# A change to a kernel

A Trainium2 kernel in raw Bass. Each change is traced through the code before it is run; then its result is given, and at the end why.

## The inputs

From the reference program:

~~~python
kernel_name = 'mk_metaformer_d2_conv_nhwc256_r4_c0e1d2'
~~~

The reference program's inputs, by name, type and shape:

~~~text
x: float32 [32, 16, 16, 64]
L0_conv_w1: float32 [3, 3, 64, 64]
L0_conv_b1: float32 [64]
L0_conv_w2: float32 [3, 3, 64, 64]
L0_conv_b2: float32 [64]
L0_ffn_router_w: float32 [8, 64]
L0_ffn_w1: float32 [8, 64, 64]
L0_ffn_b1: float32 [8, 64]
L0_ffn_w2: float32 [8, 64, 64]
L0_ffn_b2: float32 [8, 64]
L1_conv_Wd: float32 [8, 64, 64]
L1_conv_Wc: float32 [64, 512]
L1_conv_bc: float32 [64]
L1_ffn_Wr: float32 [64, 8]
L1_ffn_br: float32 [8]
L1_ffn_W1: float32 [8, 64, 64]
L1_ffn_b1: float32 [8, 64]
L1_ffn_g1: float32 [8, 64]
L1_ffn_be1: float32 [8, 64]
L1_ffn_m1: float32 [8, 64]
L1_ffn_v1: float32 [8, 64]
L1_ffn_W2: float32 [8, 64, 64]
L1_ffn_b2: float32 [8, 64]
L1_ffn_g2: float32 [8, 64]
L1_ffn_be2: float32 [8, 64]
L1_ffn_m2: float32 [8, 64]
L1_ffn_v2: float32 [8, 64]
L1_ffn_Wo: float32 [8, 64, 64]
L1_ffn_bo: float32 [8, 64]
~~~

## The kernel

This version passes the check below. Parts that the changes do not touch are left out, as marked.

~~~python
from contextlib import ExitStack
import concourse.bass as bass
from concourse import mybir
ALU = mybir.AluOpType
ACT = mybir.ActivationFunctionType
AX = mybir.AxisListType
F32 = mybir.dt.float32
F32R = mybir.dt.float32r
P = 128
B, H, W, C = 32, 16, 16, 64
E = 8
T = 4
NP = B // 2
KP = E // 2
CH = P * T
NB = NP // 2
T2 = 2 * T
NG = 4
GP = NP // NG
# ... lines 20 to 33 left out
def wait(eng, sem, value):
    if isinstance(value, int) and value <= 0:
        return
    eng.wait_ge(sem, value)
# ... lines 38 to 41 left out
def metaformer_kernel(nc, a, out):
    ctx = ExitStack()
    with ctx:
        def sb(name, shape, dt=F32):
            return ctx.enter_context(nc.sbuf_tensor(name, shape, dt))
# ... lines 47 to 50 left out
        pair = [ctx.enter_context(nc.psum_tensor(f"pair{i}", [P, 2, 512], F32)) for i in range(4)]
        bank = [pair[i // 2][:, i % 2, :] for i in range(8)]
# ... lines 53 to 58 left out
        spread = [xs_ffn[:, :, :].rearrange("p e n -> p (e n)").rearrange("p (e i n) -> p e i n", e=E, i=2),
                  hid[:, :, :, :, :].rearrange("p a b c n -> p (a b c n)").rearrange("p (e i n) -> p e i n", e=E, i=2)]
        ident = sb("ident", [P, P])
# ... lines 62 to 66 left out
        rank = sb("rank", [P, T2 * E])
# ... lines 68 to 70 left out
        cols = sb("cols", [P, NROWS])
        gw1 = sb("gw1", [P, C])
        gw2 = sb("gw2", [P, C])
# ... lines 74 to 80 stand in the diff
        wdT = sb("wdT", [C, 8, 2, C])
        wcT = sb("wcT", [C, 8, C])
        vconv = sb("vconv", [P, 8, C])
# ... lines 84 to 113 left out
        g1 = sb("g1", [P, NP])
        g2 = sb("g2", [P, NP])
        gspread = sb("gspread", [P, NP, C])
# ... lines 117 to 131 stand in the diff
        ln_sum = sb("ln_sum", [P, 2, 2, T2])
        ln_var = sb("ln_var", [P, 2, 2, T2])
        ln_rstd = sb("ln_rstd", [P, 2, 2, T2])
        ln_c = sb("ln_c", [P, 2, 2, T2, C])
        ln_x = sb("ln_x", [P, 2, 2, T2, C])
        xT_flat = xT[:, :, :, :].rearrange("p g c n -> p (g c n)")
        ln_sq = [xT_flat[:, T2 * (C + 1) * st:T2 * (C + 1) * (st + 1)].rearrange("p (t c) -> p t c", c=C + 1) for st in range(2)]
        fsum = sb("fsum", [P, T2, C])
# ... lines 140 to 149 left out
        S = sem
        x_in = [S(f"x_in{g}") for g in range(NG)]
        x_first = [S(f"x_first{half}") for half in range(2)]
        w_gate, w_moe, w_conv, w_ffn, w_vec = S("w_gate"), S("w_moe"), S("w_conv"), S("w_ffn"), S("w_vec")
# ... lines 154 to 157 left out
        own_zero = S("own_zero")
# ... lines 159 to 210 left out
        tok_T = S("tok_T")
        tok_T_copied = S("tok_T_copied")
        logits_done = S("logits_done")
# ... lines 214 to 222 stand in the diff
        hidden_scaled = S("hidden_scaled")
        second_done = S("second_done")
        moe_y_copied = S("moe_y_copied")
# ... lines 226 to 262 left out
        o_dram = out.rearrange("b h w c -> (b h w c)").rearrange("(i p n) -> p i n", p=P, n=T * C)
        def blk(t, b):
            return t[:, bass.ds(2 * b, 2), :].rearrange("p i (t c) -> p (i t) c", c=C)
# ... lines 266 to 271 stand in the diff
            return slice(GP * g, GP * (g + 1))
        def state(g, n):
            return bank[g][:, 0:GP * (C + 1)].rearrange("p (i c) -> p i c", c=C + 1)[:, :, 0:n]
        block = ctx.enter_context(nc.Block())
        @block.sync
        def _(sp):
            for half in range(2):
                first = slice(GP // 2 * half, GP // 2 * (half + 1))
                sp.dma_start(x[:, first, :], x_dram[:, first, :]).then_inc(x_first[half], 16)
            for g in range(1, NG):
                sp.dma_start(x[:, GP * g:GP * (g + 1), :], x_dram[:, GP * g:GP * (g + 1), :]).then_inc(x_in[g], 16)
            sp.wait_ge(zeroed, 2)
            for name in VECS:
                sp.dma_start(vec_rows[ROW[name]:ROW[name] + KP, :],
                             a[name].rearrange("(k two) h -> k (two h)", two=2)).then_inc(w_vec, 16)
            for half in range(2):
                s = slice(C * half, C * (half + 1))
                sp.dma_start(vec_rows[ROW_GB1:ROW_GB1 + 1, s], a["L0_conv_b1"].rearrange("(a c) -> a c", a=1)).then_inc(w_vec, 16)
                sp.dma_start(vec_rows[ROW_GB2:ROW_GB2 + 1, s], a["L0_conv_b2"].rearrange("(a c) -> a c", a=1)).then_inc(w_vec, 16)
                sp.dma_start(vec_rows[ROW_ROUTER:ROW_B1, s], a["L0_ffn_router_w"]).then_inc(w_vec, 16)
                sp.dma_start(vec_rows[ROW_B1:NROWS, s], a["L0_ffn_b1"]).then_inc(w_vec, 16)
                sp.dma_start(vec_rows[ROW_BC:ROW_BC + 1, s], a["L1_conv_bc"].rearrange("(a c) -> a c", a=1)).then_inc(w_vec, 16)
            for half in range(2):
                s = slice(C * half, C * (half + 1))
                sp.dma_start(wd[s, :, :], a["L1_conv_Wd"].rearrange("(k two) c e -> two c k e", two=2)[half]).then_inc(w_conv, 16)
            sp.dma_start(wc[:, :, :], a["L1_conv_Wc"].rearrange("o (d e) -> o d e", d=8)).then_inc(w_conv, 16)
            for half in range(2):
                s = slice(C * half, C * (half + 1))
                sp.dma_start(gw1[s, :], a["L0_conv_w1"][1, 1]).then_inc(w_gate, 16)
                sp.dma_start(gw2[s, :], a["L0_conv_w2"][1, 1]).then_inc(w_gate, 16)
            for half in range(2):
                s = slice(C * half, C * (half + 1))
                sp.dma_start(w1f[s, :].rearrange("p (e h) -> p e h", e=E), a["L0_ffn_w1"].rearrange("e c h -> c e h")).then_inc(w_moe, 16)
# ... lines 305 to 312 stand in the diff
                sp.dma_start(f2[s, :, :], a["L1_ffn_W2"].rearrange("(k two) h o -> two h k o", two=2)[half]).then_inc(w_ffn, 16)
                sp.dma_start(fo[s, :, :], a["L1_ffn_Wo"].rearrange("(k two) h c -> two h k c", two=2)[half]).then_inc(w_ffn, 16)
                sp.dma_start(fo2[s, :, :], a["L1_ffn_Wo"].rearrange("e h c -> h e c")).then_inc(w_ffn, 16)
            for part in range(2):
                sp.dma_start(bo[E * part:E * (part + 1), :], a["L1_ffn_bo"]).then_inc(w_ffn, 16)
# ... lines 318 to 328 stand in the diff
                                     rep(c_dram.ap()[b, th, 2 * k:2 * k + 2].rearrange("(a e) n -> a (e n)", a=1), 0, C)).then_inc(c_spread[k], 16)
            for b in range(NB):
                sp.wait_ge(ffn_added, b + 1)
                sp.dma_start(o_dram[:, 2 * b:2 * b + 2, :], x[:, 2 * b:2 * b + 2, :]).then_inc(stored, 16)
            sp.wait_ge(stored, 16 * NB)
        R_U16, R_FEAT, R_FEATT, R_LOG, R_MAX, R_SUB, R_SUM, R_REC, R_W, R_WH, R_WL, R_CTAB = range(1, 13)
        W_GATE, W_VEC, W_MOE, W_CONV, W_FFN = 64, 16 * (len(VECS) + 10), 16 * 12, 48, 16 * 12
        def pair_of(product, n):
            if product == "layer1":
                at = 2 * n - 1 + max(0, (n - 3) // 4) if n else 0
            elif product == "layer2":
# ... lines 340 to 342 left out
            return pair[(3, 1, 0)[at % 3]]
        @block.gpsimd
        def _(pool):
# ... lines 346 to 349 left out
            g.memset(b2m[:, :, :], 0.0).then_inc(zeroed, 1)
            g.memset(ident[:, :], 0.0).then_inc(consts, 1)
# ... lines 352 to 355 left out
            for e in range(E):
                g.memset(rank[:, :].rearrange("p (h e r) -> p h e r", h=2, e=E)[:, :, e, :], float(E - e)).then_inc(consts, 1)
# ... lines 358 to 365 left out
            fill(ident[:, :], 1.0, 0, [[-1, P]]).then_inc(consts, 1)
            n = 18
            for tile, value, step in ((half_ident, 0.5, (0, -C)), (half_mean, 1.0 / B, (0, -C, C))):
                for base in step:
                    pool.wait_ge(consts, n)
                    fill(tile[:, :], value, base, [[-1, tile.shape[1]]]).then_inc(consts, 1)
                    n += 1
            for base in (0, -E):
                pool.wait_ge(consts, n)
                fill(sel_f[:, :, :].rearrange("p k (u h) -> p k u h", u=2), 1.0, base, [[-2, KP], [-1, 2], [0, C]]).then_inc(consts, 1)
# ... lines 376 to 480 left out
            def ln_scale(st, b):
                pool.wait_ge(ln_var_ready[st], b + 1)
                wait(pool, ln_normed[st], b - 1)
                g.tensor_tensor(ln_rstd[:, st, b % 2, :], ln_var[:, st, b % 2, :], neg_half[:, 0:T2], ALU.pow).then_inc(ln_rstd_ready[st], 1)
            def ffn_normed(b):
# ... lines 486 to 489 left out
                g.tensor_tensor(ln_x[:, 1, b % 2].rearrange("p (t i) c -> p t i c", i=2), xc_, rs_, ALU.mult).then_inc(ln_normed[1], 1)
                if b < NB - 2:
                    pool.wait_ge(ln_normed[1], b + 1)
                    g.tensor_tensor(fsum[:, :, :], fsum[:, :, :], ln_x[:, 1, b % 2], ALU.add).then_inc(batch_sum, 1)
# ... lines 494 to 507 left out
            with g.Fori(0, NB) as b:
                g.tensor_tensor(x[:, bass.ds(2 * b, 2), :], x[:, bass.ds(2 * b, 2), :], ct, ALU.add).then_inc(const_added, 1)
        @block.vector
        def _(dve):
            v = nc.vector
            def over(col, n, c=C):
# ... lines 514 to 519 stand in the diff
                if first == 0:
                    dve.wait_ge(x_in[gr] if gr else x_first[0], 16)
                    wait(dve, tok_mean_var, gr - 1)
                xg = x[:, group(gr), :].rearrange("p i (t c) -> p (i t) c", c=C)
                for t in range(first, last):
# ... lines 525 to 527 left out
            def tok_aggr(gr):
# ... lines 529 to 535 left out
                v.tensor_scalar(quarter_var[:, gr % 2, :], mv2[:, gr % 2, :, 1], EPS_C, 0.25, ALU.add, ALU.mult).then_inc(tok_quarter_var, 1)
            def tok_chain(gr, first=0):
# ... lines 538 to 540 left out
                tok_stats(gr + 1, first, first + 1)
                dve.wait_ge(tok_inv_std, gr + 1)
                v.tensor_tensor(var_over[:, u, :], quarter_var[:, u, :], inv_std[:, u, :], ALU.mult).then_inc(tok_var_over, 1)
                tok_stats(gr + 1, first + 1, first + 2)
                dve.wait_ge(tok_var_over, gr + 1)
                v.tensor_tensor(twice_std[:, u, :], var_over[:, u, :], half_std[:, u, :], ALU.add).then_inc(tok_twice_std, 1)
# ... lines 547 to 553 left out
                v.scalar_tensor_tensor(out=tok_bias[:, u, :], in0=mv2[:, u, :, 0], scalar=-1.0, in1=tok_rstd[:, u, :],
                                       op0=ALU.mult, op1=ALU.mult).then_inc(tok_bias_ready, 1)
                v.scalar_tensor_tensor(out=share_1[:, u, :], in0=mv2[:, u, :, 1], scalar=float(C), in1=tok_rstd[:, u, :],
                                       op0=ALU.mult, op1=ALU.mult).then_inc(tok_share_1, 1)
# ... lines 558 to 560 left out
                v.tensor_tensor(share[:, u, :], share_1[:, u, :], tok_rstd[:, u, :], ALU.mult).then_inc(tok_share, 1)
# ... lines 562 to 585 left out
            def apply_third(gr):
                gs = group(gr)
                dve.wait_ge(third_vec, gr + 1)
                v.scalar_tensor_tensor(out=cvec[:, gs], in0=bank[gr][:, COL_THIRD:COL_THIRD + GP], scalar=-THIRD[ROUNDS], in1=Qm[:, gs, C],
                                       op0=ALU.mult, op1=ALU.add).then_inc(third_applied, 1)
            def apply_fourth(gr):
                gs = group(gr)
                dve.wait_ge(fourth_vec, gr + 1)
                v.scalar_tensor_tensor(out=yh[:, gs], in0=bank[gr][:, COL_FOURTH:COL_FOURTH + GP], scalar=-THIRD[ROUNDS + 1], in1=Qm[:, gs, C],
                                       op0=ALU.mult, op1=ALU.add).then_inc(y_terms, 1)
                dve.wait_ge(y_terms, gr + 1)
                dve.wait_ge(root_trace, gr + 1)
                v.tensor_tensor(yv[:, gs], yh[:, gs], root[:, gs], ALU.mult).then_inc(y_ready, 1)
            def gate_rows(gr):
                gs = group(gr)
                dve.wait_ge(conv2_tanh, gr + 1)
                v.scalar_tensor_tensor(out=gspread[:, gs, :], in0=over(g2[:, gs], GP), scalar=1.0,
                                       in1=rep(half_ident[:, :].rearrange("p (o c) -> p o c", o=1), 1, GP),
                                       op0=ALU.add, op1=ALU.mult).then_inc(gate_rows_ready, 1)
            def moe_stat(b, t):
                if b >= NB:
                    return
                if t == 0:
                    wait(dve, x1_ready, b)
                    wait(dve, moe_mean_var, b)
                v.bn_stats(stats[:, t, :], blk(x, b)[:, t, :]).then_inc(moe_slot_stats, 1)
            def moe_aggr(b):
                dve.wait_ge(moe_slot_stats, T2 * (b + 1))
                wait(dve, moe_var_eps, b)
                wait(dve, moe_centred, b)
                for t in range(T2):
                    last = v.bn_aggr(mv[:, t, :], stats[:, t, :])
                last.then_inc(moe_mean_var, 1)
            def moe_stats(b):
                for t in range(T2):
                    moe_stat(b, t)
                moe_aggr(b)
            def moe_sub(b):
                dve.wait_ge(moe_mean_var, b + 1)
                wait(dve, moe_normed, b)
                v.tensor_tensor(xc[:, :, :], blk(x, b), over(mv[:, 0:T2, 0], T2), ALU.subtract).then_inc(moe_centred, 1)
            def moe_mult(b):
                u = b % 2
                dve.wait_ge(moe_rstd_ready, b + 1)
                dve.wait_ge(moe_centred, b + 1)
                wait(dve, moe_residual, b - 1)
# ... lines 632 to 704 stand in the diff
                else:
                    dve.wait_ge(moe_added, b + 1)
                v.tensor_reduce(ln_sum[:, st, b % 2, :], blk(x, b), AX.X, ALU.add).then_inc(ln_summed[st], 1)
# ... lines 708 to 710 left out
                v.scalar_tensor_tensor(out=ln_c[:, st, b % 2], in0=over(ln_sum[:, st, b % 2, :], T2), scalar=-1.0 / C, in1=blk(x, b),
                                       op0=ALU.mult, op1=ALU.add).then_inc(ln_centred[st], 1)
            def ln_vars(st, b):
# ... lines 714 to 716 left out
                v.tensor_reduce(ln_var[:, st, b % 2, :], ln_sq[st], AX.X, ALU.add).then_inc(ln_var_ready[st], 1)
            def ln_mult(st, b):
# ... lines 719 to 722 left out
                v.tensor_tensor(ln_x[:, st, b % 2].rearrange("p (t i) c -> p t i c", i=2), xc_, rs_,
                                ALU.mult).then_inc(ln_last_normed if st else ln_normed[0], 1)
            def mix_add(b):
                dve.wait_ge(mix_back_done, b + 1)
                xb = x[:, 2 * b:2 * b + 2, :].rearrange("p i n -> p (i n)")
                v.tensor_tensor(xb, xb, bank[7], ALU.add).then_inc(mix_added, 1)
            def scale_f2():
                dve.wait_ge(s2_spread, 1)
                dve.wait_ge(w_ffn, W_FFN)
                for j in range(2):
                    s2 = bank[6][halves(j), :].rearrange("p (k n) -> p k n", n=P)[:, :, halves(j)]
                    v.tensor_tensor(f2[halves(j), :, :], f2[halves(j), :, :], s2, ALU.mult).then_inc(f2_scaled, 1)
            def bias_columns():
                dve.wait_ge(bn_step, 11)
                dve.wait_ge(own_zero, 1)
                for half in range(2):
                    flat = b2sel[halves(half), :, :, :].rearrange("p k s e -> p (k s e)")
                    step = 2 * E + 2
                    for part in range(2):
                        first = E * part + half
                        v.tensor_copy(flat[:, first:first + (KP - 1) * step + 1:step], bn2[halves(half), 1, :]).then_inc(b2_sel, 1)
            def shift_columns():
                for half in range(2):
                    for two in range(2):
                        v.tensor_copy(neg_shift2[halves(half), :, two], bn2[halves(two), 2, :]).then_inc(neg_shift_dup, 1)
# ... lines 748 to 813 left out
            for t in range(T2):
                moe_stat(1, t)
# ... lines 816 to 818 left out
            take_p(3, 1)
            moe_sub(1)
# ... lines 821 to 872 stand in the diff
            ln_vars(0, 2)
            for b in range(NB + 1):
# ... lines 875 to 889 left out
            rstep(R_U16, v.tensor_tensor(u16[:, :], bank[4][0:2 * E, 0:C], bo[:, :], ALU.add))
# ... lines 891 to 944 left out
        def _(act_e):
# ... lines 946 to 958 left out
            def rows_copy(gr):
                wait(act_e, gram_done, gr - 1)
                for c in range(2):
                    act_e.wait_ge(rows_T, 2 * gr + c + 1)
                    s.activation(xT[:, gr % 2, c, :], bank[4 + c][:, :], ACT.Copy).then_inc(rows_T_copied, 1)
# ... lines 964 to 967 left out
            def gate_tanh(gr):
                act_e.wait_ge(conv2_done, gr + 1)
                act_e.wait_ge(cols_ready, 2)
                s.activation(g2[:, group(gr)], bank[gr][:, COL_C2:COL_C2 + GP], ACT.Tanh, scale=0.5, bias=half_gb2[:, 0:1]).then_inc(conv2_tanh, 1)
            def gate_out(gr):
                act_e.wait_ge(gate_in_psum, gr + 1)
                s.activation(gate[:, group(gr), :].rearrange("p i c -> p (i c)"), bank[4 + gr % 2][:, 0:GP * C], ACT.Copy).then_inc(gate_ready, 1)
# ... lines 975 to 982 left out
            s.activation(cols[:, :], bank[7][:, 0:NROWS], ACT.Copy).then_inc(cols_ready, 1)
            act_e.wait_ge(cols_ready, 1)
            s.activation(half_gb2[:, :], cols[:, ROW_GB2:ROW_GB2 + 1], ACT.Copy, scale=0.5).then_inc(cols_ready, 1)
# ... lines 986 to 988 left out
            s.activation(wdT[:, :, 0, :], bank[6][0:C, :].rearrange("p (d c) -> p d c", d=8), ACT.Copy).then_inc(conv_wTs, 1)
            rows_copy(2)
            tok_norm(3)
            s.activation(wdT[:, :, 1, :], bank[6][0:C, :].rearrange("p (d c) -> p d c", d=8), ACT.Copy).then_inc(conv_wTs, 1)
            rows_copy(3)
            act_e.wait_ge(conv_wT, 2)
            s.activation(wcT[:, :, :].rearrange("p d c -> p (d c)"), bank[7][0:C, :], ACT.Copy).then_inc(conv_wTs, 1)
            act_e.wait_ge(consts_v, 2)
            for i in range(2):
                s.activation(router[halves(i), i, :], cols[halves(i), ROW_ROUTER:ROW_B1], ACT.Copy).then_inc(router_ready, 1)
            act_e.wait_ge(consts, 24)
            s.activation(sel[:, :, :], sel_f[:, :, :], ACT.Copy).then_inc(w_hi, 1)
# ... lines 1001 to 1005 left out
            gate_out(1)
            act_e.wait_ge(conv_v, 1)
# ... lines 1008 to 1032 stand in the diff
            def ln_square(st, b):
                act_e.wait_ge(ln_centred[st], b + 1)
                wait(act_e, ln_var_ready[st], b)
                s.activation(ln_sq[st][:, :, 0:C], ln_c[:, st, b % 2], ACT.Square, scale=0.125).then_inc(ln_squared[st], 1)
            def mix_pad(b):
# ... lines 1038 to 1040 left out
                for j in range(2):
                    dst = xp[:, b % 2, 1:H + 1, j, 1:W + 1].rearrange("p r (w t) -> p r w t", t=T)
                    last = s.activation(dst, src[:, j], ACT.Copy)
                last.then_inc(mix_padded, 1)
            def mix_bias(b):
                act_e.wait_ge(conv_done, b + 1)
                wait(act_e, mix_back_done, b - 1)
                for i in range(2):
                    src = pair[2 * (b % 2)][:, i, 0:2 * P].rearrange("p (r j q u) -> p u j r q", r=H, j=2, u=2)
# ... lines 1050 to 1053 left out
            def ffn_in(b):
                act_e.wait_ge(ffn_T, b + 1)
                s.activation(xs_ffn[:, b, :], bank[2 + b % 2][:, :], ACT.Copy).then_inc(ffn_T_copied, 1)
            evac_x(0)
            evac_x(1)
            tanh(0)
            c_copy(0)
            gelu(0, 0)
            gate_relu(2)
            gate_relu(3)
            gate_tanh(2)
# ... lines 1065 to 1090 stand in the diff
            ln_square(0, 2)
            for b in range(NB + 3):
                if b + 1 < NB:
# ... lines 1094 to 1104 left out
            def first_relu(n):
# ... lines 1106 to 1108 left out
                s.activation(hid1[:, n % 2, :, :], pair_of("layer1", n)[:, :, :], ACT.Relu, scale=bn1[:, 0, k:k + 1],
                             bias=bn1[:, 1, k:k + 1]).then_inc(layer1_relu, 1)
            def evac_f(b):
                act_e.wait_ge(layer3_done, KP * (b + 1))
                wait(act_e, ffn_y_back, b)
                s.activation(yTf[:, :, :], pair[2][:, :, 0:2 * P], ACT.Copy).then_inc(ffn_y_copied, 1)
# ... lines 1115 to 1120 left out
            s.activation(wT[:, :], bank[1][0:2 * E, :], ACT.Copy).then_inc(rt_scalar, 1)
            for i in range(2):
                act_e.wait_ge(rt_spread, 2 * i + 2)
                s.activation(wspread[:, 2 * i + 1].rearrange("p u t n -> p (u t n)"), bank[5][:, :], ACT.Copy).then_inc(rt_copied_scalar, 1)
# ... lines 1125 to 1130 left out
        def _(pe):
# ... lines 1132 to 1264 left out
            def moe_x(b):
                pe.wait_ge(moe_normed, b + 1)
                wait(pe, tok_T_copied, b)
                wait(pe, moe_added, b - 3)
                for j in range(T):
                    last = t.transpose(bank[6][:, P * j:P * (j + 1)], xnb[:, b % 2, 2 * j:2 * j + 2, :].rearrange("p i c -> p (i c)"), ident[:, :])
                last.then_inc(tok_T, 1)
            def moe_logits(b):
                pe.wait_ge(tok_T_copied, b + 1)
                wait(pe, c_copied, b)
                o = bank[7][:, 0:T2 * E].rearrange("p (h e i u) -> p h u i e", h=2, e=E, i=2)
                for j in range(T):
# ... lines 1277 to 1322 stand in the diff
                for j in range(T):
                    last = t.transpose(o[:, j], yTs[:, P * j:P * (j + 1)], ident[:, :])
                last.then_inc(moe_y_back, 1)
            def mix_x(b):
# ... lines 1327 to 1330 left out
                for j in range(T):
                    last = t.transpose(bank[6][:, P * j:P * (j + 1)], ln_x[:, 0, b % 2, 2 * j:2 * j + 2, :].rearrange("p i c -> p (i c)"), ident[:, :])
                last.then_inc(mix_T, 1)
            def ffn_x(b):
# ... lines 1335 to 1340 left out
                for j in range(T):
                    last = t.transpose(o[:, j], ln_x[:, 1, b % 2, 2 * j:2 * j + 2, :].rearrange("p i c -> p (i c)"), ident[:, :])
# ... lines 1343 to 1374 left out
            moe_logits(0)
            cube(2, 2)
            cube(3, 2)
            moe_x(1)
# ... lines 1379 to 1382 left out
            pe.wait_ge(w_moe, W_MOE)
# ... lines 1384 to 1387 left out
            moe_c(0)
            moe_logits(1)
# ... lines 1390 to 1392 left out
            gate_conv2(3)
            gate_spread(2)
            gate_spread(3)
# ... lines 1396 to 1426 stand in the diff
                if b < NB:
                    mix_conv(b)
                if b >= 1:
# ... lines 1430 to 1437 left out
            def ffn1(n):
# ... lines 1439 to 1443 left out
                elif n > KP and k == 3:
# ... lines 1445 to 1568 left out
~~~

## The check

Each version is built for the chip and then run in the instruction-level simulator with its race detector on. The run must end, and the outputs must be finite and agree with the reference within bounds. A version can fail by a data race, a semaphore race, a deadlock, NaN or inf, wrong values, a read of memory that it has not written, or a refusal by the build. The simulator fills memory that was never written with NaN and refuses most reads of bytes that still belong to an earlier tile.

## Change 1, to the kernel above

~~~diff
--- before.py
+++ after.py
@@ -74,7 +74,7 @@
         half_gb2 = sb("half_gb2", [P, 1])
         w1f = sb("w1f", [P, E * C])
         w2 = sb("w2", [P, E, C])
-        b2m = sb("b2m", [T2 * E, T2, C])
+        b2m = sb("b2m", [P, T, C])
         router = sb("router", [P, 2, E])
         wd = sb("wd", [P, 4, C])
         wc = sb("wc", [C, 8, C])
@@ -117,15 +117,15 @@
         xc = sb("xc", [P, T2, C])
         xnb = sb("xnb", [P, 2, T2, C])
         xs = sb("xs", [P, 3, CH])
-        scaled = sb("scaled", [P, 2, 2, 2, 2 * P])
+        scaled = sb("scaled", [P, 3, 2, 2, 2 * P])
         yTs = sb("yTs", [P, CH])
         yTf = sb("yTf", [P, 2, 2 * P])
         one1 = sb("one1", [P, T2 * E])
         m12 = sb("m12", [P, 6, T2])
         tmp, raw1, one2, diff = (bank[7][:, T2 * E * n:T2 * E * (n + 1)] for n in range(4, 8))
         both = sb("both", [P, T2 * E])
-        cw = sb("cw", [P, T2 * E])
-        cT = sb("cT", [T2 * E, 2, P])
+        cw = sb("cw", [P, 2, C])
+        cT = sb("cT", [P, 2, P])
         c_dram = nc.dram_tensor("c_dram", [NB, 2, E, CH], F32)
         xp = sb("xp", [P, 2, PADH, 2, PADW])
         cvs = sb("cvs", [P, 2, 2, 2, P])
@@ -214,9 +214,8 @@
         route_step = S("route_step")
         route_tanh = S("route_tanh")
         c_T = S("c_T")
-        bias_in = S("bias_in")
         c_copied = S("c_copied")
-        c_written = S("c_written")
+        c_written = [S(f"c_written{h}") for h in range(2)]
         c_spread = [S(f"c_spread{k}") for k in range(KP)]
         hidden_done = S("hidden_done")
         hidden_gelu = S("hidden_gelu")
@@ -266,6 +265,7 @@
         COL_TRACE, COL_THIRD, COL_FOURTH, COL_C1, COL_C2 = 272, 288, 292, 296, 300
         SCALAR_SLOTS = 10
         THIRD = [2.25 ** k / 3.0 for k in range(ROUNDS + 2)]
+        ROUTE = 16
         def halves(j):
             return slice(C * j, C * (j + 1))
         def group(g):
@@ -305,8 +305,8 @@
                 sp.dma_start(w2[s, :, :], a["L0_ffn_w2"].rearrange("e h c -> h e c")).then_inc(w_moe, 16)
             for th in range(2):
                 for it in range(T):
-                    first = T * E * th + it
-                    sp.dma_start(b2m[first:first + T * (E - 1) + 1:T, T * th + it, :], a["L0_ffn_b2"]).then_inc(w_moe, 16)
+                    first = C * th + it
+                    sp.dma_start(b2m[first:first + T * (E - 1) + 1:T, it, :], a["L0_ffn_b2"]).then_inc(w_moe, 16)
             for half in range(2):
                 s = slice(C * half, C * (half + 1))
                 sp.dma_start(f1f[s, :].rearrange("p (e h) -> p e h", e=E), a["L1_ffn_W1"].rearrange("e c h -> c e h")).then_inc(w_ffn, 16)
@@ -318,11 +318,9 @@
             sp.dma_start(wr[:, :], a["L1_ffn_Wr"]).then_inc(w_ffn, 16)
             sp.dma_start(br[:, :], rep(a["L1_ffn_br"].rearrange("(a e) -> a e", a=1), 0, P)).then_inc(w_ffn, 16)
             for b in range(NB):
-                sp.wait_ge(c_copied, b + 1)
-                sp.dma_start(c_dram.ap()[b].rearrange("h e (r n) -> (h e r) n", r=T), cT[:, b % 2, :]).then_inc(c_written, 16)
-                sp.wait_ge(c_written, 16 * (b + 1))
+                sp.wait_ge(c_written[b % 2], 32 * (b // 2 + 1))
                 for k in range(KP):
-                    wait(sp, hidden_scaled, KP * (b - 2) + k + 1)
+                    wait(sp, hidden_scaled, 2 * (KP * (b - 2) + k + 1))
                     wait(sp, c_spread[k], 32 * b)
                     for th in range(2):
                         sp.dma_start(spread[b % 2][halves(th), 2 * k:2 * k + 2, :, :].rearrange("p e i n -> p (e i n)"),
@@ -514,6 +512,7 @@
                 return rep(col.rearrange("p (n o) -> p n o", o=1), 2, c)
             v.memset(Pm[:, :, C:C + 1], 1.0).then_inc(ones_set, 1)
             v.memset(b2sel[:, :, :, :], 0.0).then_inc(own_zero, 1)
+            v.memset(cw[:, :, :], 0.0).then_inc(own_zero, 1)
             def tok_stats(gr, first, last):
                 if gr >= NG:
                     return
@@ -632,73 +631,77 @@
                 wait(dve, tok_T, b - 1)
                 v.tensor_tensor(xnb[:, u].rearrange("p (t i) c -> p t i c", i=2), xc[:, :, :].rearrange("p (i t) c -> p t i c", i=2),
                                 rep(rstd[:, 0:T2].rearrange("p (i t o) -> p t i o", i=2, o=1), 3, C), ALU.mult).then_inc(moe_normed, 1)
-            ROUTE = 16
-            def route(b, part, ahead=NB):
-                base = ROUTE * b
+            def route(b, n):
                 lg = bank[7][:, 0:T2 * E]
                 mx = lambda i: m12[:, i, :]
                 by_e = lambda flat: flat.rearrange("p (h e r) -> p h r e", h=2, e=E)
                 bc = lambda col: rep(col.rearrange("p (h r o) -> p h r o", h=2, o=1), 3, E)
+                weights = cw[:, :, 0:T * E]
                 TT = v.tensor_tensor
-                def step(n, after):
-                    dve.wait_ge(route_step, base + after)
-                if part == 0:
+                if n == 1:
                     dve.wait_ge(logits_done, b + 1)
-                    v.tensor_reduce(mx(0), by_e(lg), AX.X, ALU.max).then_inc(route_step, 1)
-                    moe_stat(ahead, 0)
-                    step(2, 1)
-                    TT(by_e(raw1), by_e(lg), bc(mx(0)), ALU.is_equal).then_inc(route_step, 1)
-                    moe_stat(ahead, 1)
-                    step(3, 2)
-                    TT(raw1, raw1, rank[:, :], ALU.mult).then_inc(route_step, 1)
-                    moe_stat(ahead, 2)
-                    step(4, 3)
-                    v.tensor_reduce(mx(2), by_e(raw1), AX.X, ALU.max).then_inc(route_step, 1)
-                    moe_stat(ahead, 3)
-                    step(5, 4)
-                    TT(by_e(one1[:, :]), by_e(raw1), bc(mx(2)), ALU.is_equal).then_inc(route_step, 1)
-                    moe_stat(ahead, 4)
-                    step(6, 5)
-                    v.scalar_tensor_tensor(out=tmp, in0=one1[:, :], scalar=-3.0e38, in1=lg, op0=ALU.mult, op1=ALU.add).then_inc(route_step, 1)
-                    moe_stat(ahead, 5)
-                    step(7, 6)
-                    v.tensor_reduce(mx(1), by_e(tmp), AX.X, ALU.max).then_inc(route_step, 1)
-                    step(8, 7)
+                else:
+                    dve.wait_ge(route_step, ROUTE * b + (7 if n == 9 else 12 if n == 14 else n - 1))
+                if n == 8:
                     wait(dve, route_tanh, b)
-                    TT(mx(4), mx(1), mx(0), ALU.subtract).then_inc(route_step, 1)
-                    TT(by_e(one2), by_e(tmp), bc(mx(1)), ALU.is_equal).then_inc(route_step, 1)
-                if part == 1:
-                    step(10, 9)
-                    TT(one2, one2, rank[:, :], ALU.mult).then_inc(route_step, 1)
-                    moe_stat(ahead, 6)
-                    step(11, 10)
-                    v.tensor_reduce(mx(3), by_e(one2), AX.X, ALU.max).then_inc(route_step, 1)
-                    moe_stat(ahead, 7)
-                    step(12, 11)
-                    TT(by_e(one2), by_e(one2), bc(mx(3)), ALU.is_equal).then_inc(route_step, 1)
-                    step(13, 12)
-                    TT(diff, one2, one1[:, :], ALU.subtract).then_inc(route_step, 1)
-                    TT(both[:, :], one1[:, :], one2, ALU.add).then_inc(route_step, 1)
-                if part == 2:
+                if n == 15:
                     dve.wait_ge(route_tanh, b + 1)
-                    step(15, 14)
-                    TT(by_e(diff), by_e(diff), bc(mx(5)), ALU.mult).then_inc(route_step, 1)
-                    step(16, 15)
+                if n == 16:
                     wait(dve, c_T, b)
-                    TT(cw[:, :], diff, both[:, :], ALU.add).then_inc(route_step, 1)
+                    dve.wait_ge(own_zero, 2)
+                if n == 1:
+                    op = v.tensor_reduce(mx(0), by_e(lg), AX.X, ALU.max)
+                elif n == 2:
+                    op = TT(by_e(raw1), by_e(lg), bc(mx(0)), ALU.is_equal)
+                elif n == 3:
+                    op = TT(raw1, raw1, rank[:, :], ALU.mult)
+                elif n == 4:
+                    op = v.tensor_reduce(mx(2), by_e(raw1), AX.X, ALU.max)
+                elif n == 5:
+                    op = TT(by_e(one1[:, :]), by_e(raw1), bc(mx(2)), ALU.is_equal)
+                elif n == 6:
+                    op = v.scalar_tensor_tensor(out=tmp, in0=one1[:, :], scalar=-3.0e38, in1=lg, op0=ALU.mult, op1=ALU.add)
+                elif n == 7:
+                    op = v.tensor_reduce(mx(1), by_e(tmp), AX.X, ALU.max)
+                elif n == 8:
+                    op = TT(mx(4), mx(1), mx(0), ALU.subtract)
+                elif n == 9:
+                    op = TT(by_e(one2), by_e(tmp), bc(mx(1)), ALU.is_equal)
+                elif n == 10:
+                    op = TT(one2, one2, rank[:, :], ALU.mult)
+                elif n == 11:
+                    op = v.tensor_reduce(mx(3), by_e(one2), AX.X, ALU.max)
+                elif n == 12:
+                    op = TT(by_e(one2), by_e(one2), bc(mx(3)), ALU.is_equal)
+                elif n == 13:
+                    op = TT(diff, one2, one1[:, :], ALU.subtract)
+                elif n == 14:
+                    op = TT(both[:, :], one1[:, :], one2, ALU.add)
+                elif n == 15:
+                    op = TT(by_e(diff), by_e(diff), bc(mx(5)), ALU.mult)
+                else:
+                    op = TT(weights, diff.rearrange("p (h q) -> p h q", h=2), both[:, :].rearrange("p (h q) -> p h q", h=2), ALU.add)
+                op.then_inc(route_step, 1)
+            def route_alone(b, first, last, ahead=NB):
+                for n in range(first, last + 1):
+                    route(b, n)
+                    if n <= 6:
+                        moe_stat(ahead, n - 1)
+                    elif n in (10, 11):
+                        moe_stat(ahead, n - 4)
             def moe_add(b):
                 dve.wait_ge(moe_y_back, b + 1)
                 dve.wait_ge(moe_residual, b + 1)
                 xb = x[:, 2 * b:2 * b + 2, :].rearrange("p i n -> p (i n)")
                 v.tensor_tensor(xb, xb, bank[7 if b == NB - 1 else 6], ALU.add).then_inc(moe_added, 1)
-            def moe_scale(b, k):
+            def moe_scale(b, k, u):
                 N = KP * b + k
-                dve.wait_ge(c_spread[k], 32 * (b + 1))
-                dve.wait_ge(hidden_gelu, 2 * N + 2)
-                wait(dve, second_done, N - 1)
-                v.tensor_tensor(scaled[:, N % 2].rearrange("p u i n -> p i u n"),
-                                pair[N % 2][:, :, :].rearrange("p i (u n) -> p i u n", u=2),
-                                spread[b % 2][:, 2 * k:2 * k + 2, :, :].rearrange("p u i n -> p i u n"), ALU.mult).then_inc(hidden_scaled, 1)
+                if u == 0:
+                    dve.wait_ge(c_spread[k], 32 * (b + 1))
+                dve.wait_ge(hidden_gelu, 2 * N + u + 1)
+                wait(dve, second_done, N - 2)
+                v.tensor_tensor(scaled[:, N % 3, u], pair[N % 2][:, :, 2 * P * u:2 * P * (u + 1)],
+                                spread[b % 2][:, 2 * k + u, :, :], ALU.mult).then_inc(hidden_scaled, 1)
             def ln_start(st, b):
                 if st:
                     dve.wait_ge(mix_added, b + 1)
@@ -821,52 +824,74 @@
             take_q(2, 2)
             take_q(3, 2)
             moe_mult(1)
-            route(0, 0, 2)
+            route_alone(0, 1, 9, 2)
             take_p(2, 2)
             take_p(3, 2)
-            route(0, 1, 2)
+            route_alone(0, 10, 14, 2)
             take_q(2, 3)
             take_q(3, 3)
-            route(0, 2)
+            route_alone(0, 15, 16)
             apply_third(2)
             apply_third(3)
             moe_aggr(2)
             apply_fourth(2)
             apply_fourth(3)
-            route(1, 0, 3)
+            route_alone(1, 1, 9, 3)
             gate_rows(2)
             gate_rows(3)
-            route(1, 1, 3)
+            route_alone(1, 10, 14, 3)
             moe_aggr(3)
+            route_alone(1, 15, 16)
             for b in range(NB - 1):
-                if b == 0:
-                    route(1, 2)
-                moe_scale(b, 0)
-                if b:
-                    route(b + 1, 2)
-                moe_scale(b, 1)
+                more = b + 2 < NB
+                def steps(first, last):
+                    if more:
+                        for n in range(first, last + 1):
+                            route(b + 2, n)
+                moe_scale(b, 0, 0)
+                moe_scale(b, 0, 1)
+                moe_scale(b, 1, 0)
+                moe_scale(b, 1, 1)
                 if b == NB - 2:
                     ln_start(0, 0)
-                moe_scale(b, 2)
+                for n in range(1, 5):
+                    steps(n, n)
+                    moe_stat(b + 4, n - 1)
+                steps(5, 5)
+                moe_scale(b, 2, 0)
+                steps(6, 6)
+                moe_stat(b + 4, 4)
+                steps(7, 7)
+                moe_scale(b, 2, 1)
+                steps(8, 9)
+                moe_stat(b + 4, 5)
+                steps(10, 10)
                 if b:
                     moe_add(b - 1)
-                if b + 2 < NB:
-                    route(b + 2, 0, b + 4)
-                moe_scale(b, 3)
-                if b + 2 < NB:
-                    route(b + 2, 1, b + 4)
+                steps(11, 11)
+                moe_scale(b, 3, 0)
+                steps(12, 12)
+                moe_stat(b + 4, 6)
+                moe_stat(b + 4, 7)
+                steps(13, 14)
+                moe_scale(b, 3, 1)
+                steps(15, 16)
                 if b + 4 < NB:
                     moe_aggr(b + 4)
             b = NB - 1
-            moe_scale(b, 0)
+            moe_scale(b, 0, 0)
+            moe_scale(b, 0, 1)
             ln_vars(0, 0)
-            moe_scale(b, 1)
+            moe_scale(b, 1, 0)
+            moe_scale(b, 1, 1)
             ln_start(0, 1)
             ln_mult(0, 0)
-            moe_scale(b, 2)
+            moe_scale(b, 2, 0)
+            moe_scale(b, 2, 1)
             moe_add(b - 1)
             ln_vars(0, 1)
-            moe_scale(b, 3)
+            moe_scale(b, 3, 0)
+            moe_scale(b, 3, 1)
             ln_start(0, 2)
             ln_mult(0, 1)
             moe_add(b)
@@ -1008,25 +1033,29 @@
             s.activation(vconv[:, :, :], bank[7][:, :].rearrange("p (d o) -> p d o", d=8), ACT.Copy).then_inc(conv_vs, 1)
             def evac_x(b):
                 act_e.wait_ge(tok_T, b + 1)
-                wait(act_e, hidden_done, KP * (b - 2))
+                wait(act_e, hidden_done, 2 * KP * (b - 2))
                 s.activation(xs[:, b % 3, :], bank[6], ACT.Copy).then_inc(tok_T_copied, 1)
             def tanh(b):
-                act_e.wait_ge(route_step, 16 * b + 8)
-                wait(act_e, route_step, 16 * (b - 1) + 15)
+                act_e.wait_ge(route_step, ROUTE * b + 8)
+                wait(act_e, route_step, ROUTE * (b - 1) + 15)
                 s.activation(m12[:, 5, :], m12[:, 4, :], ACT.Tanh, scale=0.5).then_inc(route_tanh, 1)
             def c_copy(b):
                 act_e.wait_ge(c_T, b + 1)
-                wait(act_e, c_written, 16 * (b - 1))
+                wait(act_e, c_written[b % 2], 32 * (b // 2))
                 wait(act_e, second_done, KP * (b - 2) + 1)
-                s.activation(cT[:, b % 2, :], bank[7][0:T2 * E, P:2 * P], ACT.Copy, scale=0.5).then_inc(c_copied, 1)
+                s.activation(cT[:, b % 2, :], bank[7][:, P:2 * P], ACT.Copy, scale=0.5).then_inc(c_copied, 1)
+                act_e.wait_ge(c_copied, b + 1)
+                for th in range(2):
+                    act_e.dma_start(c_dram.ap()[b, th].rearrange("e (r n) -> (e r) n", r=T),
+                                    cT[C * th:C * th + T * E, b % 2, :]).then_inc(c_written[b % 2], 16)
             def evac_y(b):
                 act_e.wait_ge(second_done, KP * (b + 1))
                 wait(act_e, moe_y_back, b)
                 s.activation(yTs[:, :].rearrange("p (h n) -> p h n", h=2), pair[2][:, :, 0:2 * P], ACT.Copy).then_inc(moe_y_copied, 1)
             def gelu(b, k):
                 N = KP * b + k
-                act_e.wait_ge(hidden_done, N + 1)
                 for u in range(2):
+                    act_e.wait_ge(hidden_done, 2 * N + u + 1)
                     h = pair[N % 2][:, :, 2 * P * u:2 * P * (u + 1)]
                     e = ROW_B1 + 2 * k + u
                     s.activation(h, h, ACT.Gelu, bias=cols[:, e:e + 1]).then_inc(hidden_gelu, 1)
@@ -1065,26 +1094,28 @@
             gate_tanh(3)
             gate_out(2)
             gate_out(3)
+            tanh(1)
+            evac_x(2)
             for b in range(NB):
                 if b:
+                    if b + 2 < NB:
+                        evac_x(b + 2)
                     gelu(b, 0)
-                if b == 0:
-                    tanh(1)
-                if b + 2 < NB:
-                    evac_x(b + 2)
+                    if b + 1 < NB:
+                        c_copy(b + 1)
                 if b == NB - 1:
                     ln_square(0, 0)
                 gelu(b, 1)
                 if b:
                     evac_y(b - 1)
-                if b + 1 < NB:
-                    c_copy(b + 1)
+                else:
+                    c_copy(1)
                 gelu(b, 2)
                 if b == NB - 1:
                     ln_square(0, 1)
-                gelu(b, 3)
                 if b + 2 < NB:
                     tanh(b + 2)
+                gelu(b, 3)
             act_e.wait_ge(consts_v, 1)
             mix_pad(0)
             evac_y(NB - 1)
@@ -1277,46 +1308,42 @@
                     last = t.matmul(o[:, j // 2, j % 2], xs[:, b % 3, P * j:P * (j + 1)], router[:, :, :], start=True, stop=True)
                 last.then_inc(logits_done, 1)
             def moe_c(b):
-                pe.wait_ge(route_step, 16 * (b + 1))
-                t.transpose(bank[7][0:T2 * E, P:2 * P], cw[:, :], ident[:, :]).then_inc(c_T, 1)
+                pe.wait_ge(route_step, ROUTE * (b + 1))
+                t.transpose(bank[7][:, P:2 * P], cw[:, :, :].rearrange("p h q -> p (h q)"), ident[:, :]).then_inc(c_T, 1)
             def moe_first(b, k):
                 N = KP * b + k
-                wait(pe, hidden_scaled, N - 1)
                 if k == 0:
                     pe.wait_ge(tok_T_copied, b + 1)
                 for u in range(2):
                     e = 2 * k + u
+                    wait(pe, hidden_scaled, 2 * (N - 2) + u + 1)
                     for i in range(2):
                         for th in range(2):
                             last = t.matmul(pair[N % 2][halves(th), i, 2 * P * u:2 * P * (u + 1)], w1f[halves(i), C * e:C * (e + 1)],
                                             xs[halves(i), b % 3, 2 * P * th:2 * P * (th + 1)], start=True, stop=True)
-                last.then_inc(hidden_done, 1)
+                    last.then_inc(hidden_done, 1)
             def moe_bias(b):
                 wait(pe, moe_y_copied, b)
                 pe.wait_ge(c_copied, b + 1)
-                for th in (1, 0):
-                    for u in range(2):
+                for u in range(2):
+                    for th in range(2):
                         for i in range(2):
-                            last = t.matmul(pair[2][halves(i), th, P * u:P * (u + 1)], b2m[:, 4 * th + 2 * i + u, :], cT[:, b % 2, :],
-                                            start=(u == 0), stop=False)
-                    if th:
-                        last.then_inc(bias_in, 1)
+                            t.matmul(pair[2][halves(i), th, P * u:P * (u + 1)], b2m[halves(th), 2 * i + u, :], cT[halves(th), b % 2, :],
+                                     start=(u == 0), stop=False)
             def moe_second(b, k):
                 N = KP * b + k
                 if k == 0:
                     moe_bias(b)
-                pe.wait_ge(hidden_scaled, N + 1)
                 for u in range(2):
+                    pe.wait_ge(hidden_scaled, 2 * N + u + 1)
                     for th in range(2):
-                        if k == 0 and u == 0 and th:
-                            pe.wait_ge(bias_in, b + 1)
                         for i in range(2):
-                            last = t.matmul(pair[2][halves(i), th, 0:2 * P], w2[halves(th), 2 * k + u, :], scaled[halves(th), N % 2, u, i, :],
+                            last = t.matmul(pair[2][halves(i), th, 0:2 * P], w2[halves(th), 2 * k + u, :], scaled[halves(th), N % 3, u, i, :],
                                             start=False, stop=(k == KP - 1 and u == 1))
                 last.then_inc(second_done, 1)
             def moe_back(b):
                 pe.wait_ge(moe_y_copied, b + 1)
-                wait(pe, tok_T_copied, min(b + 3, NB))
+                wait(pe, tok_T_copied, min(b + 4, NB))
                 if b == NB - 1:
                     pe.wait_ge(c_copied, NB)
                 o = bank[7 if b == NB - 1 else 6].rearrange("p (i t c) -> p t i c", i=2, t=T)
@@ -1396,31 +1423,33 @@
             pe.wait_ge(conv2_tanh, 4)
             moe_first(0, 1)
             pe.wait_ge(gate_ready, 4)
+            moe_x(2)
+            moe_c(1)
+            moe_logits(2)
             for b in range(NB):
                 if b:
                     moe_first(b, 0)
+                    if b + 1 < NB:
+                        moe_c(b + 1)
                     moe_second(b - 1, 2)
-                if b + 2 < NB:
-                    moe_x(b + 2)
-                if b:
                     moe_first(b, 1)
                     moe_second(b - 1, 3)
-                if b + 1 < NB:
-                    moe_c(b + 1)
+                    if b + 2 < NB:
+                        moe_logits(b + 2)
                 moe_first(b, 2)
                 moe_second(b, 0)
                 if b:
                     moe_back(b - 1)
-                if b + 2 < NB:
-                    moe_logits(b + 2)
                 moe_first(b, 3)
                 moe_second(b, 1)
+                if b + 3 < NB:
+                    moe_x(b + 3)
             mix_x(0)
             moe_second(NB - 1, 2)
             moe_second(NB - 1, 3)
             moe_back(NB - 1)
             pe.wait_ge(hidden_gelu, 8 * NB)
-            pe.wait_ge(hidden_scaled, KP * NB)
+            pe.wait_ge(hidden_scaled, 2 * KP * NB)
             for b in range(NB + 1):
                 if b + 1 < NB:
                     mix_x(b + 1)
~~~

### Trace

1. Hunks in order.
- `b2m` becomes [128, 4, 64]; `scaled` gets 3 slots; `cw` becomes [128, 2, 64]; `cT` becomes [128, 2, 128].
- `bias_in` is removed; `c_written` splits into two semaphores; `ROUTE` moves outward.
- The `b2m` loads go to partitions `64*th+it`, step 4.
- SP loses the `c_dram` write; its `hidden_scaled` wait doubles.
- VectorE memsets `cw`, a second `own_zero` increment.
- `route` is split into steps; `moe_scale` runs per `u`; VectorE is reordered.
- ScalarE: the `evac_x` wait doubles, `c_copy` issues the `c_dram` DMAs, `gelu` waits per `u`, order changes.
- TensorE: `moe_first` waits and increments per `u`, `moe_bias` uses partition halves, `moe_back` waits `b + 4`, order changes.

2. PSUM map. `pair[i]` is [128, 2, 512] fp32, so `pair[i][:, j, :]` is bank `2i+j`, 2 KiB per partition. Hidden step N uses `pair[N % 2]`. The index `i` picks the bank, and `u` picks columns `256u:256(u+1)` inside both banks. So `u = 0` and `u = 1` share the same two banks. The matmuls write `halves(th)` for `th` 0 and 1, which covers all four quadrants.

3. `hidden_done`, first trip N = 0. `moe_first` now runs `last.then_inc(hidden_done, 1)` inside the `u` loop, so the count is 1 after the four `u = 0` matmuls. `gelu(0, 0)` waits `hidden_done >= 2*0+0+1 = 1`, then reads and writes `pair[0][:, :, 0:256]`, banks 0 and 1, all partitions. TensorE goes on to `u = 1`, whose wait value is `2*(0-2)+1+1 = -2`, skipped by `wait`. Those matmuls write `pair[0][.., i, 256:512]`, banks 0 and 1 again. Does anything order the ScalarE access against them? The matmuls wait on nothing from ScalarE's Gelu. The first Gelu waits only for count 1. Before the change it waited `N + 1`, incremented after all eight matmuls. The Trainium skill, "PSUM — Partial Sum Buffer", states that two engines on one bank and quadrant at once raise a collision even on disjoint columns, and that guarding must be by bank and quadrant, not by address. ScalarE and TensorE are unordered on banks 0 and 1 at N = 0.

4. Middle and last trips. N = 5 (b = 1, k = 1, `pair[1]`, banks 2 and 3): the `u = 0` matmuls wait `hidden_scaled >= 7`, which is `moe_scale` of N = 3, `u = 0` only. The scale of N = 3, `u = 1` (count 8) reads columns 256:512 of the same banks and is unordered against these writes. Gelu `u = 0` waits 11, while `u = 1` matmuls raise the count to 12 afterwards. N = 31: Gelu waits 63, the last matmuls give 64; the gap repeats on every trip.

5. ScalarE against VectorE. `moe_scale(b, k, 0)` waits `hidden_gelu >= 2N+1` and reads columns 0:256 of `pair[N % 2]`. The `u = 1` Gelu, which gives `2N+2`, reads and writes columns 256:512 of those banks and waits only on `hidden_done`. The old wait was `2 * N + 2`. This is a second unordered same-bank pair. By address, each half is ordered correctly, so only the bank rule is broken.

6. Count totals. `hidden_done`, `hidden_gelu` and `hidden_scaled` each reach 2·4·8 = 64; the final waits `8 * NB` and `2 * KP * NB` are both 64. `evac_x(3)` waits `hidden_done >= 8`, all of block 0, the last first-layer reader of `xs[:, 0]`. `evac_x(2)` waits 0 and fills a fresh slot. SP at b = 2, k = 0 waits `hidden_scaled >= 2`, both readers of `spread[0]` experts 0 and 1. These counts agree.

7. `scaled` slots. The write for N goes to slot `N % 3`, last read by `moe_second` of N−3, whose increment gives `second_done = N-2`. The wait is `N - 2`; at N = 3 it is 1. The slot is free when written.

8. `c_written`. Block b adds 32 to `c_written[b % 2]`. SP waits `32 * (b // 2 + 1)`: 32, 32, 64, up to 128 at b = 7. `c_copy(b)` waits `32 * (b // 2)` before it overwrites `cT` and issues again, so each semaphore carries one block's two DMAs at a time. `act_e.wait_ge(c_copied, b + 1)` orders the DMA read after the copy. A DMA from ScalarE of 32 partitions, fp32 to fp32, needs no cast. This path closes.

9. `cw`, `cT`, `b2m`. Step 16 writes `cw[:, :, 0:32]`; columns 32:64 hold the memset zeros, ordered by `own_zero >= 2`. The transpose fills `bank[7][:, 128:256]` on 128 partitions; rows 32:64 and 96:128 are zero. The `b2m` rows run `first` to `first+28`, at most 95; the rest is zero from the GpSimd memset that `zeroed >= 2` covers. `bias_columns` still waits `own_zero >= 1`, now with two increments from the VectorE queue; the first issued is the `b2sel` memset, and it sits far earlier. That is a weak candidate for a semaphore complaint.

10. `moe_bias`. `th` picks both the row half and the bank (4 or 5), so different row tiles write different banks. `moe_second` uses the same pairing, which is what `bias_in` guarded before. `start=(u == 0)` clears bits per bank and quadrants of `halves(i)`; `u = 1` overwrites clear columns. The removal of `bias_in` is covered.

11. `route` waits. Step 9 waits 7, step 14 waits 12, step 10 waits 9, step 15 waits 14, step 16 waits 15, as in the old parts. Sixteen increments per block match `ROUTE`.

12. Deadlock check, b = 1. TensorE: first(1,0), c(2), second(0,2), first(1,1), second(0,3), logits(3). `moe_c(2)` needs `route_step >= 48`, from `steps(15, 16)` of VectorE trip 0, after `moe_scale(0,3,1)`, `gelu(0,3)` and `tanh(2)`, all fed by TensorE trip 0. `moe_logits(3)` needs `evac_x(3)` and `c_copy(2)`, both early in ScalarE trip 1. `moe_back(0)` needs `tok_T_copied >= 4`, met by `evac_x(3)`. `moe_x(4)` waits `moe_added >= 1`, and `moe_add(0)` follows `moe_back(0)`. The producers of `moe_normed` for b ≥ 2 and of `moe_residual` lie in omitted lines. The printed waits form no cycle.

13. Banks 6 and 7. `moe_x(2)` writes bank 6 after `gate_ready >= 4` and `tok_T_copied >= 2`. `moe_c(1)` follows route step 32; `moe_logits(2)` waits `c_copied >= 2`. `moe_c(b+1)` precedes `moe_logits(b+2)`, and route reads follow `logits_done`. Bank 7 stays serialised.

14. Weighing. Counts, shapes, zero fill and slot reuse hold, and no cycle appears. The fault met first, and present on every schedule, is the unordered pair in step 3: the `u = 0` Gelu on banks 0 and 1 against the `u = 1` matmuls at N = 0. Steps 4 and 5 add further same-bank pairs. The columns are disjoint, so a detector working purely by address would stay silent; by the bank rule this is a conflict. The forecast is a data race as a PSUM bank conflict.

Verdict before the run: it fails with a data race (chance of passing: 27 in 100).

### Result

The version failed with a data race.

~~~text
PsumBankConflict: PSUM bank conflict (core 0): DVE READ(pair1) and the earlier Activation WRITE(pair1) both use PSUM bank 2, partitions 0-31, and nothing orders them: the earlier instruction is Activation instruction #85 and engine DVE is only synchronized with Activation instructions through #84.
Prior Instruction I-2197 : ACT Activation wait:S[hidden_done]>=4 out=[dt.float32@pair1_set+256:[[1024, 128], [512, 2], [1, 256]]] in=[dt.float32@pair1_set+256:[[1024, 128], [512, 2], [1, 256]], dt.float32@cols_set+55:[[60, 128], [1, 1]], 1, 0] func=ActivationFunctionType.Gelu  update:S[hidden_gelu]++1
Current Instruction I-1117 : DVE TensorTensor wait:S[hidden_gelu]>=3 out=[dt.float32@scaled_set+1024:[[3072, 128], [1, 512]]] in=[dt.float32@pair1_set:[[1024, 128], [512, 2], [1, 256]], dt.float32@xs_ffn_set+1024:[[4096, 128], [1, 512]]] op=AluOpType.mult  update:S[hidden_scaled]++1
~~~

## Trying a fix

Step 5 found it: at N = 1, `moe_scale` waits `hidden_gelu >= 3`, covering Activation #84, while Gelu #85 (`hidden_done >= 4`) writes bank 2. Steps 3 and 4 name the sibling waits. Row tiles `i` have separate banks here and `u` picks only columns within them, so all three waits must cover both halves.

~~~diff
--- before.py
+++ after.py
@@ -699,5 +699,5 @@
                 if u == 0:
                     dve.wait_ge(c_spread[k], 32 * (b + 1))
-                dve.wait_ge(hidden_gelu, 2 * N + u + 1)
+                dve.wait_ge(hidden_gelu, 2 * N + 2)
                 wait(dve, second_done, N - 2)
                 v.tensor_tensor(scaled[:, N % 3, u], pair[N % 2][:, :, 2 * P * u:2 * P * (u + 1)],
@@ -1056,5 +1056,5 @@
                 N = KP * b + k
                 for u in range(2):
-                    act_e.wait_ge(hidden_done, 2 * N + u + 1)
+                    act_e.wait_ge(hidden_done, 2 * N + 2)
                     h = pair[N % 2][:, :, 2 * P * u:2 * P * (u + 1)]
                     e = ROW_B1 + 2 * k + u
@@ -1317,5 +1317,5 @@
                 for u in range(2):
                     e = 2 * k + u
-                    wait(pe, hidden_scaled, 2 * (N - 2) + u + 1)
+                    wait(pe, hidden_scaled, 2 * (N - 1))
                     for i in range(2):
                         for th in range(2):
~~~

Each hand-over of a hidden pair now covers both banks: eight matmuls, then two Gelus, then two scales, then the matmuls of N + 2. Totals stay 64. The later waits form no cycle in the printed order: `moe_first(b, 2)` needs only `moe_scale(b, 0, 1)`, issued before the routing steps. The main risk is a second fault behind this early stop, in the reordered bank 6 and 7 work or in left-out waits. Chance of passing: 82 in 100.

The patched version passed the check.

The run confirms that whole-pair waits clear the conflict, and that nothing hidden behind it fails the check; the patched version was not run on a chip. It is a cure by real order. It gives up the overlap of the two `u` halves on a hidden pair, while the split scales, the third `scaled` slot and the per-`u` waits of `moe_second` stay. The three waits were tried together, so none is proven alone.

## Why change 1 failed

The deciding rule is in the Trainium skill, "PSUM — Partial Sum Buffer": two engines on one bank and quadrant collide even on disjoint columns. `u` selects columns, while `i` selects the bank.

Before the change `dve.wait_ge(hidden_gelu, 2 * N + 2)` kept the scale behind both Gelus. On a chip (not run), that page says an overlap raises `PSUM_COLLISION` and corrupts reads or drops writes.

The trace in hindsight. Step 5 decided it, though its pair is ordered at N = 0: `route(1, 15)`, issued before `moe_scale(0, 0, 0)`, waits `route_tanh >= 2`, and ScalarE issues `tanh(1)` after `gelu(0, 0)`. Step 14 is false in "The fault met first ... is the unordered pair in step 3 ... at N = 0": the first reported pair is VectorE against ScalarE at N = 1. The TensorE pairs of steps 3 and 4 went unreported, and the patched version orders both kinds.

Step 3's claim that the engines are unordered at N = 0 is not shown. The place of `moe_first(0, 0)` is in left-out lines, and if it precedes `moe_c(0)`, the wait on `c_T` in `c_copy(0)` orders `gelu(0, 0)` after all eight matmuls.

Step 4 is false in calling the scale of N = 3, `u = 1` unordered against the N = 5 writes: `moe_c(2)` precedes `moe_first(1, 1)` and waits `route_step >= 48`, which VectorE raises after `moe_scale(0, 3, 1)`. The slip is real at N = 2, where the `u = 0` matmuls wait `hidden_scaled >= 1` and nothing printed orders them after `moe_scale(0, 0, 1)`. Step 4 is also false in "the gap repeats on every trip": at N = 1, `gelu(0, 1)` follows `evac_x(2)`, whose wait `tok_T >= 3` is met by `moe_x(2)`, issued after `moe_first(0, 1)`.

The message settles step 14's doubt: between two engines in PSUM the detector works by bank and quadrant. Step 9's doubt about `own_zero` falls away: the second increment comes from the same queue, after the one that `bias_columns` counts. Step 12 rested on left-out producers of `moe_normed` and `moe_residual`; the patched version ran to the end with them.

To carry over. When a handshake between engines over a PSUM tile is split into finer steps, work out which index selects the bank and which selects columns. If the split runs along columns of the same bank and quadrant, every two accesses to that bank and quadrant by different engines must still be ordered, one wholly before the other, even where their columns are disjoint.
